# A change to a kernel

A Trainium2 kernel in raw Bass. Each change is traced through the code before it is run; then its result is given, and at the end why.

## The inputs

From the reference program:

~~~python
kernel_name = 'mk_recurrent_d1_jaxref_r8_f9e0ab'
_drawn_inputs = setup_inputs
def setup_inputs(seed: int=0):
    np.random.seed(seed)
    _w = jnp.asarray
    def _L0_attn_setup():
        import jax, jax.numpy as jnp
        import numpy as np
        B, S, D, H = (2, 256, 128, 16)
        HD = D // H
        key = jax.random.key(seed)
        ks = jax.random.split(key, 5)
        x = jax.random.normal(ks[0], (B, S, D), dtype=jnp.float32)
        qk_w = jax.random.normal(ks[1], (D, 2 * D), dtype=jnp.float32) * 0.02
        qk_b = jnp.zeros((2 * D,), dtype=jnp.float32)
        v_w = jax.random.normal(ks[2], (D, D), dtype=jnp.float32) * 0.02
        cproj_w = jax.random.normal(ks[3], (D, D), dtype=jnp.float32) * 0.02
        resid_gain = jnp.ones((1, H, 1, 1), dtype=jnp.float32)
        skip_gain = jnp.ones((1, H, 1, 1), dtype=jnp.float32)
        centre_gain = jnp.ones((1, H, 1, 1), dtype=jnp.float32)
        return {'x': x, 'qk_w': qk_w, 'qk_b': qk_b, 'v_w': v_w, 'cproj_w': cproj_w, 'resid_gain': resid_gain, 'skip_gain': skip_gain, 'centre_gain': centre_gain}
    _L0_attn_in = _L0_attn_setup()
    def _L0_ffn_setup():
        import jax, jax.numpy as jnp
        import numpy as np
        CAPACITY_FACTOR = 1.25
        key = jax.random.key(seed)
        k1, k2, k3, k4 = jax.random.split(key, 4)
        B, S, D, E, H = (2, 256, 128, 16, 512)
        inputs = jax.random.normal(k1, (B, S, D), dtype=jnp.float32)
        gate_w = jax.random.normal(k2, (E, D), dtype=jnp.float32) / np.float32(np.sqrt(D))
        w1 = jax.random.normal(k3, (E, D, H), dtype=jnp.float32) / np.float32(np.sqrt(D))
        w2 = jax.random.normal(k4, (E, H, D), dtype=jnp.float32) / np.float32(np.sqrt(H))
        return {'inputs': inputs, 'gate_w': gate_w, 'w1': w1, 'w2': w2}
    _L0_ffn_in = _L0_ffn_setup()
    _d = {'L0_attn_x': _L0_attn_in['x'], 'L0_attn_qk_w': _L0_attn_in['qk_w'], 'L0_attn_qk_b': _L0_attn_in['qk_b'], 'L0_attn_v_w': _L0_attn_in['v_w'], 'L0_attn_cproj_w': _L0_attn_in['cproj_w'], 'L0_attn_resid_gain': _L0_attn_in['resid_gain'], 'L0_attn_skip_gain': _L0_attn_in['skip_gain'], 'L0_attn_centre_gain': _L0_attn_in['centre_gain'], 'L0_ffn_gate_w': _L0_ffn_in['gate_w'], 'L0_ffn_w1': _L0_ffn_in['w1'], 'L0_ffn_w2': _L0_ffn_in['w2']}
    _x0 = _d['L0_attn_x']
    _d['L0_attn_x'] = jax.random.normal(jax.random.fold_in(jax.random.key(seed), 1), (4, 512, 128), dtype=_x0.dtype)
    del _x0
    return _d
def setup_inputs(seed=0):
    import zlib
    import numpy as np
    out = dict(_drawn_inputs(seed))
    spreads = {'L0_attn_qk_b': (0.0, 0.8),
     'L0_attn_resid_gain': (1.0, 0.6),
     'L0_attn_skip_gain': (1.0, 0.6),
     'L0_attn_centre_gain': (1.0, 0.6)}
    factors = {'L0_attn_qk_w': 8.0,
     'L0_attn_v_w': 8.0,
     'L0_attn_cproj_w': 8.0,
     'L0_ffn_gate_w': 8.0,
     'L0_ffn_w1': 8.0,
     'L0_ffn_w2': 8.0}
    for name, (base, spread) in spreads.items():
        noise = np.random.default_rng([zlib.crc32(name.encode()), seed]).standard_normal(out[name].shape)
        drawn = base * np.exp(spread * noise) if base else spread * noise
        out[name] = jnp.asarray(drawn.astype(out[name].dtype))
    for name, factor in factors.items():
        out[name] = (out[name] * factor).astype(out[name].dtype)
    return out
~~~

## The kernel

This version passes the check below. Parts that the changes do not touch are left out, as marked.

~~~python
from contextlib import ExitStack
import numpy as np
import concourse.bass as bass
from concourse import mybir
F32 = mybir.dt.float32
BF16 = mybir.dt.bfloat16
I32 = mybir.dt.int32
U32 = mybir.dt.uint32
ALU = mybir.AluOpType
ACT = mybir.ActivationFunctionType
AX = mybir.AxisListType
P = 128
NEG = -1.0e30
ONE_ONE = float(np.array([0x3F803F80], np.uint32).view(np.float32)[0])
DROPPED = 1.0e6
def attention_moe_block(nc, x, qk_w, qk_b, v_w, cproj_w, resid_gain, skip_gain, centre_gain, gate_w, w1, w2, out):
    B, S, D = x.shape
    H = resid_gain.shape[1]
    HD = D // H
    E, _, F = w1.shape
    T = B * S
    CAP = int(1.25 * T / E)
    NT = T // P
    QT = S // P
    G = 4
    NG = H // G
    FC = F // P
    SLOTS = E * CAP
    SB = SLOTS // P
    PAIRS = 6
    R = PAIRS * HD
    MR = R + 3
    S1N = 2 * G + G // 2 + 1
    S2N = 2 * G + G // 2
    VB = (NT + 2) // 3
    WR = 3
    PART_PAIRS = ((0, 0), (0, 1), (1, 0), (1, 1), (0, 2), (2, 0))
    SCALE = float(HD) ** -0.5
    assert D == P and S == 4 * P and HD == 8 and H == 16 and SLOTS % P == 0
    K = B * NG
    LAG = 2
    STAGES = range(-LAG, K)
    SILU_AT = 13
    tasks = {}
    def place(kind, arg, stage, step):
        tasks.setdefault((stage, step), []).append((kind, arg))
    V_AHEAD = VB
    for i in range(V_AHEAD, VB):
        place("v", i, -2, i + 1)
    place("route_a", 0, -2, 2)
    place("route_b", 0, -2, 5)
    place("qk", 1, 0, 3)
    place("qk_low", 1, 0, 4)
    place("place", 1, 0, 4)
    for b in range(2, B):
        place("qk", b, (b - 1) * NG - 1, 3)
        place("qk_low", b, (b - 1) * NG - 1, 4)
        place("place", b, (b - 1) * NG, 4)
    for k in range(K):
        place("maxT", k, k - 1, 1)
        place("max_low", k, k - 1, 2)
    for k in range(1, K):
        for kb, step in enumerate((0, 2, 4, 5)):
# ... lines 64 to 72 left out
    for stage, n in zip(range(3, 9), (3, 3, 3, 3, 2, 2)):
        for j in range(n):
            e = at - 3
            at += 1
            step = j * 8 // n
            place("hid", (e, 0), stage, step)
            place("hid", (e, 1), stage, step + 1)
            place("res", e, stage, step + 3)
    for i in range(SB // 4):
        place("resT", i, 9, 1 + i)
    GATHER_AT = {10: range(0, NT // 2), 11: range(NT // 2, NT)}
    place("attT", 0, SILU_AT, ("late", 4))
    place("proj", 0, SILU_AT, ("late", 8))
    for b in range(1, B - 1):
        place("attT", b, K - 3 + b, 3)
        place("proj", b, K - 3 + b, 7)
    def stage_order(k):
        order, late = [], []
        for i in range(S1N):
            if k >= 0 and i < S2N:
                order.append(("s2", i))
            if k + LAG < K:
                (late if k == SILU_AT else order).append(("s1", i))
            order += tasks.get((k, i), ())
            late += tasks.get((k, ("late", i)), ())
        if k == SILU_AT:
            order.append(("silu", 0))
        return order + late
    orders = {k: stage_order(k) for k in STAGES}
    uses = ["columns", "xT0", "q0", "k0"] + [f"xT{b}" for b in range(1, B)] + [f"v{i}" for i in range(V_AHEAD)]
    for k in STAGES:
        for kind, arg in orders[k]:
# ... lines 105 to 114 left out
    with ExitStack() as ctx:
        def sb(name, shape, dt=F32):
            return ctx.enter_context(nc.sbuf_tensor(name, shape, dt))
        def sem(name):
            return ctx.enter_context(nc.semaphore(name))
        def dram(name, shape, dt):
            return nc.dram_tensor(name, shape, dt, kind="Internal").ap()
        max_rows = dram("max_rows", [K, 3, G, S], BF16)
        slot_rows = dram("slot_rows", [SLOTS, D], F32)
# ... lines 124 to 126 left out
        probs = sb("probs", [P, 2, S2N, S])
        x_sb = sb("x_sb", [P, NT, D])
        xn = sb("xn", [P, NT, D])
        fg = xn
# ... lines 131 to 137 left out
        parts = sb("parts", [P, 2, 3, S], BF16)
        rest = sb("rest", [P, 2, S])
# ... lines 140 to 158 left out
        before = sb("before", [P, P], BF16)
# ... lines 160 to 163 left out
        mv = sb("mv", [P, NT, 2])
        rstd = sb("rstd", [P, 4, NT])
        lg = sb("lg", [P, NT, E])
        rt = oT_sb[:, :, :].rearrange("p a t -> p (a t)")[:, 0:3 * NT * E].rearrange("p (a t e) -> p a t e", a=3, t=NT)
        rtc = sb("rtc", [P, 8, NT])
        onehot = sb("onehot", [P, NT, E], BF16)
        ev = sb("ev", [P, E])
        idx = sb("idx", [P, NT], I32)
# ... lines 172 to 181 left out
        def bank(name):
            return ctx.enter_context(nc.psum_tensor(name, [P, 512], F32))
# ... lines 184 to 205 left out
        rstd_ready = sem("rstd_ready")
        xn_ready = [sem(f"xn_ready{b}") for b in range(B)]
# ... lines 208 to 211 left out
        mid_ready = sem("mid_ready")
        lo_ready = sem("lo_ready")
# ... lines 214 to 219 left out
        gate_exp_ready = sem("gate_exp_ready")
        prob_ready = sem("prob_ready")
        idx_ready = sem("idx_ready")
        slots_cleared = sem("slots_cleared")
        scattered = sem("scattered")
        slots_loaded = sem("slots_loaded")
        w_ring = [sem(f"w_ring{i}") for i in range(WR)]
        results_stored = sem("results_stored")
        fg_cleared = sem("fg_cleared")
        gathered = sem("gathered")
        silu_ready = sem("silu_ready")
        s1_full = sem("s1_full")
        s1_free = sem("s1_free")
        s2_full = sem("s2_full")
        s2_free = sem("s2_free")
        masked = sem("masked")
        weighed = sem("weighed")
        o_copied = sem("o_copied")
        nm_hi_ready = sem("nm_hi_ready")
        nm_mid_ready = sem("nm_mid_ready")
        nm_lo_ready = sem("nm_lo_ready")
        max_stored = [sem(f"max_stored{i}") for i in range(2)]
        max_placed = [sem(f"max_placed{i}") for i in range(2)]
        cum_gain_step = sem("cum_gain_step")
        skip_ready = sem("skip_ready")
        base_ready = sem("base_ready")
        norm_step = sem("norm_step")
        attn_ready = sem("attn_ready")
        gated_ready = sem("gated_ready")
        y_ready = sem("y_ready")
        y_stored = [sem(f"y_stored{i}") for i in range(2)]
        def take(name):
            n = use_of[name]
            if n >= 2:
                nc.tensor.wait_ge(mi_free[n % 2], n // 2)
            return mi_bank[n % 2]
        def full(name):
            return mi_full[use_of[name] % 2]
        def free(name):
            return mi_free[use_of[name] % 2]
        def wait_full(eng, name):
            eng.wait_ge(full(name), use_of[name] // 2 + 1)
            return mi_bank[use_of[name] % 2]
        def wait_free(eng, name):
            eng.wait_ge(free(name), use_of[name] // 2 + 1)
        def wait_x_turned(eng, b):
            wait_free(eng, f"xT{b}")
        def placed_dmas(b):
            return PAIRS + (1 if b >= 2 else 0)
        def query_blocks(g, i):
            if i < 2 * G:
                return [(g * G + i % G, QT - 1 - i // G)]
            if i < S1N - 1:
                return [(g * G + 2 * (i - 2 * G) + j, 1) for j in range(2)]
            return [(g * G + j, 0) for j in range(G)]
        def normalise_x(eng, engine, b):
            eng.wait_ge(rstd_ready, 2 if b else 1)
            for t in range(b * QT, (b + 1) * QT):
                ins = engine.tensor_scalar(xn[:, t, :], x_sb[:, t, :], mv[:, t, 0:1], rstd[:, 0, t:t + 1],
                                           ALU.subtract, ALU.mult)
            ins.then_inc(xn_ready[b], 1)
        block = ctx.enter_context(nc.Block())
        @block.sync
        def _(sp):
            for b in range(B):
                sp.dma_start(x_sb[:, b * QT:(b + 1) * QT, :], x[b].rearrange("(t p) d -> p t d", p=P))\
                    .then_inc(x_loaded[b], 16)
            sp.dma_start(wvg[:, 0:D], v_w).then_inc(wv_loaded, 16)
            sp.dma_start(wc[:, :], cproj_w).then_inc(wc_loaded, 16)
            for i, gain in enumerate((resid_gain, skip_gain, centre_gain)):
                sp.dma_start(gains[:, i, :], gain.rearrange("a h b c -> (a b c) h").to_broadcast([P, H]))\
                    .then_inc(gains_loaded, 16)
            by_part = parts[:, :, :, :].rearrange("p i c t -> p (i c) t")
            def place_parts(b):
                par = b % 2
                if b >= 2:
                    sp.wait_ge(s2_full, (b - 1) * NG * S2N)
                    sp.dma_start(qs[R:MR, par], qs[64:64 + MR - R, par]).then_inc(parts_placed[b], 16)
                else:
                    sp.wait_ge(q_filled[b], 1)
                    sp.wait_ge(k_filled, b + 1)
                for row, (cq, ck) in enumerate(PART_PAIRS):
                    if row == 0:
                        sp.wait_ge(hi_ready, 2 * b + 2)
                    elif row == 1:
                        sp.wait_ge(mid_ready, 2 * b + 2)
                    elif row == 4:
                        sp.wait_ge(lo_ready, 2 * b + 2)
                    rows = slice(row * HD, (row + 1) * HD)
                    sp.dma_start(stack[rows, par], by_part[:, cq:4 + ck:3 + ck - cq, :]).then_inc(parts_placed[b], 16)
            def load_expert(e):
                if e >= WR:
                    wait_full(sp, f"res{e - WR}")
                sp.dma_start(w1_sb[:, e % WR, :], w1[e]).then_inc(w_ring[e % WR], 16)
                sp.dma_start(w2_sb[:, e % WR], w2[e].rearrange("(c p) d -> p c d", p=P)).then_inc(w_ring[e % WR], 16)
            def place_max(k):
                sp.wait_ge(nm_lo_ready, k + 1)
                b, g = divmod(k, NG)
                sp.dma_start(max_rows[k].rearrange("c h (t q) -> (h t) c q", q=P), negm[:, k % 2]).then_inc(max_stored[k % 2], 16)
                sp.wait_ge(max_stored[k % 2], 16 * (k // 2 + 1))
                sp.dma_start(stack[R:MR, b % 2, g * G:(g + 1) * G, 0, :], max_rows[k]).then_inc(max_placed[k % 2], 16)
            def store_y(b):
                sp.wait_ge(y_ready, b + 1)
                sp.dma_start(out[b].rearrange("(t p) d -> p t d", p=P),
                             y_sb[:, b % 2, :].rearrange("p (t d) -> p t d", t=QT)).then_inc(y_stored[b % 2], 16)
            place_parts(0)
            sp.wait_ge(slots_filled, 1)
            sp.dma_start(slot_rows.rearrange("(k p) d -> p k d", p=P), slot_sb[:, :, :]).then_inc(slots_cleared, 16)
            for e in range(WR):
                load_expert(e)
            for k in STAGES:
                for kind, arg in orders[k]:
# ... lines 332 to 335 left out
                    elif kind == "slots_load":
                        sp.wait_ge(scattered, 16 * NT)
                        sp.dma_start(slot_sb[:, :, :], slot_rows.rearrange("(k p) d -> p k d", p=P))\
                            .then_inc(slots_loaded, 16)
                    elif kind == "res" and arg + WR < E:
                        load_expert(arg + WR)
                    elif kind == "resT" and arg == SB // 4 - 1:
                        for i in range(SB // 4):
                            wait_free(sp, f"resT{i}")
                        sp.dma_start(result_rows.rearrange("(k p) d -> p k d", p=P), slot_sb[:, :, :])\
                            .then_inc(results_stored, 16)
                    elif kind == "proj":
                        store_y(arg)
# ... lines 349 to 352 left out
        def _(pool):
            nc.gpsimd.memset(identf[:, :], 0.0).then_inc(const_step, 1)
            nc.gpsimd.memset(onesf[:, :], 1.0).then_inc(const_step, 1)
            nc.gpsimd.memset(onesb[:, :], 1.0).then_inc(const_step, 1)
            nc.gpsimd.memset(maskneg[:, :], 0.0).then_inc(const_step, 1)
            pool.wait_ge(const_step, 4)
            nc.gpsimd.affine_select(out=identf[:, :], in_=identf[:, :], compare_op=ALU.not_equal, fill=1.0,
                                    base=0, pattern=[[-1, P]], channel_multiplier=1).then_inc(const_step, 1)
            nc.gpsimd.affine_select(out=maskneg[:, :], in_=maskneg[:, :], compare_op=ALU.is_ge, fill=NEG,
                                    base=0, pattern=[[-1, P]], channel_multiplier=1)
            pool.wait_ge(const_step, 5)
            nc.gpsimd.tensor_copy(identb[:, :], identf[:, :]).then_inc(consts_ready, 1)
            nc.gpsimd.memset(ks[:, 0].bitcast(F32), ONE_ONE).then_inc(k_filled, 1)
            nc.gpsimd.memset(qs[:, 0].bitcast(F32), 0.0).then_inc(q_filled[0], 1)
            nc.gpsimd.affine_select(out=before[:, :], in_=onesb[:, :], compare_op=ALU.is_gt, fill=0.0,
                                    base=0, pattern=[[1, P]], channel_multiplier=-1)
            nc.gpsimd.affine_select(out=upto[:, :], in_=onesf[:, :], compare_op=ALU.is_ge, fill=0.0,
                                    base=0, pattern=[[1, P]], channel_multiplier=-1)
            nc.gpsimd.iota(ev[:, :], [[1, E]], base=-E, channel_multiplier=0,
                           allow_small_or_imprecise_dtypes=True)
            nc.gpsimd.iota(row_i[:, :], [[P, QT]], base=1, channel_multiplier=1).then_inc(consts_ready, 1)
            nc.gpsimd.memset(v_aug[:, :, :, HD:HD + 1], 1.0).then_inc(ones_filled, 1)
            for b in range(2, B):
                normalise_x(pool, nc.gpsimd, b)
            nc.gpsimd.memset(slot_sb[:, :, :], 0.0).then_inc(slots_filled, 1)
            nc.gpsimd.memset(qs[:, 1].bitcast(F32), 0.0).then_inc(q_filled[1], 1)
            nc.gpsimd.memset(ks[:, 1].bitcast(F32), ONE_ONE).then_inc(k_filled, 1)
            def scatter():
                pool.wait_ge(idx_ready, 1)
                pool.wait_ge(slots_cleared, 16)
                for t in range(NT):
                    pool.indirect_dma_start(
                        slot_rows, bass.IndirectOffsetOnAxis(ap=idx[:, t:t + 1].bitcast(U32), axis=0),
                        xn[:, t, :], None, bounds_check=SLOTS - 1, oob_is_err=False).then_inc(scattered, 16)
            def gather(t):
                pool.indirect_dma_start(
                    fg[:, t, :], None, result_rows,
                    bass.IndirectOffsetOnAxis(ap=idx[:, t:t + 1].bitcast(U32), axis=0),
                    bounds_check=SLOTS - 1, oob_is_err=False).then_inc(gathered, 16)
            def prefix_values(b):
                if b == 0:
                    pool.wait_ge(v_ready, VB)
                    pool.wait_ge(gains_loaded, 48)
                else:
                    wait_full(pool, f"cum{b - 1}")
                    if b >= 2:
                        wait_full(pool, f"k{b}")
                va = v_aug[:, b * QT:(b + 1) * QT, :, 0:HD]
                pre = v_pre[:, :, :].rearrange("p t (h d) -> p t h d", h=H)
                nc.gpsimd.tensor_tensor(pre[:, 0], va[:, 0], va[:, 1], ALU.add).then_inc(vpre_ready, 1)
                pool.wait_ge(vpre_ready, 2 * b + 1)
                nc.gpsimd.tensor_tensor(pre[:, 1], pre[:, 0], va[:, 2], ALU.add).then_inc(vpre_ready, 1)
                for t in range(QT):
                    ins = nc.gpsimd.tensor_tensor(
                        attn[:, b * QT + t, :].rearrange("p (h d) -> p h d", h=H), va[:, t],
                        gains[:, 1, :].rearrange("p (h o) -> p h o", o=1).to_broadcast([P, H, HD]), ALU.mult)
                ins.then_inc(skip_ready, 1)
            def mask_probs(k, tokens):
                par = k % 2
                blocks = probs[:, par, :, :].rearrange("p u (c q) -> p (u c) q", q=P)
                for n, first, apart in ((G, 0, QT), (2 * G, G * QT, QT), (2 * G, G * QT + 3, QT), (S2N, 2 * G * QT, 2)):
                    pool.wait_ge(s2_free, k * S2N + n)
                    v = blocks[:, first:first + apart * (G - 1) + 1:apart, :]
                    nc.gpsimd.affine_select(out=v, in_=v, compare_op=ALU.is_ge, fill=0.0, base=0,
                                            pattern=[[0, G], [1, P]], channel_multiplier=-1).then_inc(masked, 1)
                    for t in tokens[:2]:
                        gather(t)
                    tokens = tokens[2:]
            prefix_values(0)
            scatter()
            pool.wait_ge(scattered, 16 * NT)
            nc.gpsimd.memset(fg[:, :, :], 0.0).then_inc(fg_cleared, 1)
            for k in range(K):
                if k % NG == 1 and k // NG + 1 < B:
                    prefix_values(k // NG + 1)
                if k == min(GATHER_AT):
                    pool.wait_ge(fg_cleared, 1)
                    pool.wait_ge(results_stored, 16)
                mask_probs(k, GATHER_AT.get(k, range(0)))
        @block.scalar
        def _(act):
            act.dma_start(wqk_raw, qk_w).then_inc(wqk_loaded, 16)
            act.dma_start(gate_sb[:, :], gate_w).then_inc(small_loaded, 16)
            act.dma_start(brow_raw, qk_b.rearrange("(o n) -> o n", o=1)).then_inc(small_loaded, 16)
            act.wait_ge(const_step, 4)
            nc.scalar.activation(warm[:, :], onesf[:, 0:1], ACT.Sqrt)
            act.wait_ge(small_loaded, 32)
            nc.scalar.activation(brow[:, :, :, :], brow_raw.rearrange("o (i h d) -> o i d h", i=2, h=H), ACT.Copy)\
                .then_inc(brow_turned, 1)
            act.wait_ge(wqk_loaded, 16)
            nc.scalar.activation(wqk[:, :, :, :], wqk_raw.rearrange("p (i h d) -> p i d h", i=2, h=H), ACT.Copy)\
                .then_inc(wqk_turned, 1)
            def deviation(turn):
                act.wait_ge(var_ready, turn + 1)
                ts = slice(turn * QT, NT if turn else QT)
                nc.scalar.activation(rstd[:, 1, ts], rstd[:, 0, ts], ACT.Sqrt).then_inc(std_ready, 1)
            def copy_xT(b):
                m = wait_full(act, f"xT{b}")
                nc.scalar.activation(xnT[b], m[:, :], ACT.Copy).then_inc(free(f"xT{b}"), 1)
            def split_hi(b):
                if b:
                    act.wait_ge(parts_placed[b - 1], 16 * placed_dmas(b - 1))
                else:
                    wait_free(act, "columns")
                for i, n in enumerate("qk"):
                    m = wait_full(act, f"{n}{b}")
                    nc.scalar.activation(parts[:, i, 0, :], m[:, :], ACT.Identity,
                                         bias=bias[:, i:i + 1]).then_inc(hi_ready, 1)
            def split_mid(b):
                for i, n in enumerate("qk"):
                    wait_free(act, f"{n}{b}")
                    nc.scalar.activation(parts[:, i, 1, :], rest[:, i, :], ACT.Copy).then_inc(mid_ready, 1)
            deviation(0)
            m = wait_full(act, "columns")
            nc.scalar.activation(wvg[:, D:D + E], m[:, 0:E], ACT.Copy).then_inc(wvg_ready, 1)
            nc.scalar.activation(bias[:, :], m[:, E:E + 2], ACT.Copy).then_inc(free("columns"), 1)
            deviation(1)
            copy_xT(0)
            split_hi(0)
            split_mid(0)
            for b in range(1, B):
                copy_xT(b)
            act.wait_ge(ones_filled, 1)
            def copy_values(i):
                m = wait_full(act, f"v{i}")
                n = min(3, NT - 3 * i)
                vg = m[:, 0:n * (D + E)].rearrange("p (t c) -> p t c", t=n)
                nc.scalar.activation(v_aug[:, 3 * i:3 * i + n, :, 0:HD],
                                     vg[:, :, 0:D].rearrange("p t (h d) -> p t h d", h=H), ACT.Copy).then_inc(v_ready, 1)
                nc.scalar.activation(lg[:, 3 * i:3 * i + n, :], vg[:, :, D:D + E], ACT.Copy).then_inc(free(f"v{i}"), 1)
            for i in range(V_AHEAD):
                copy_values(i)
            def exponential(k, i):
                n = k * S2N + i
                if i == 0 and k >= 2:
                    act.wait_ge(weighed, k - 1)
                act.wait_ge(s2_full, n + 1)
                nc.scalar.activation(probs[:, k % 2, i, :], s2_bank[n % 3][:, :], ACT.Exp,
                                     scale=SCALE).then_inc(s2_free, 1)
            def copy_o(k):
                act.wait_ge(weighed, k + 1)
                if k >= 2:
                    wait_full(act, f"oT{k - 2}")
                nc.scalar.activation(oT_sb[:, k % 2, :], o_bank[:, :], ACT.Copy).then_inc(o_copied, 1)
            def copy_attT(b):
                m = wait_full(act, f"attT{b}")
                nc.scalar.activation(att_T[:, :], m[:, :], ACT.Copy).then_inc(free(f"attT{b}"), 1)
            def part(k, kind, arg):
# ... lines 501 to 504 left out
                elif kind == "route_a":
                    act.wait_ge(gate_shift_ready, 1)
                    nc.scalar.activation(rt[:, 1], rt[:, 0], ACT.Exp).then_inc(gate_exp_ready, 1)
                elif kind == "qk":
# ... lines 509 to 511 left out
                elif kind == "slotT":
                    m = wait_full(act, f"slotT{arg}")
                    nc.scalar.activation(slot_xT[:, arg * 4 * P:(arg + 1) * 4 * P], m[:, :], ACT.Copy)\
                        .then_inc(free(f"slotT{arg}"), 1)
                elif kind == "hid":
                    e, c = arg
                    m = wait_full(act, f"hid{e}_{c}")
                    nc.scalar.activation(hid[:, e % 2, 2 * c:2 * c + 2, :],
                                         m[:, 0:2 * CAP].rearrange("p (c s) -> p c s", c=2), ACT.Relu)\
# ... lines 521 to 523 left out
                elif kind == "maxT":
                    m = wait_full(act, f"maxT{arg}")
                    if arg >= 2:
                        act.wait_ge(max_stored[arg % 2], 16 * (arg // 2))
                    nc.scalar.activation(negm[:, arg % 2, 0, :], m[0:G * QT, 0:P], ACT.Copy, scale=-1.0)\
                        .then_inc(nm_hi_ready, 1)
                elif kind == "max_low":
                    wait_free(act, f"maxT{arg}")
                    nc.scalar.activation(negm[:, arg % 2, 1, :], mrest[:, :], ACT.Copy).then_inc(nm_mid_ready, 1)
                elif kind == "silu":
                    act.wait_ge(gathered, 16 * NT)
                    act.wait_ge(prob_ready, 1)
                    for t in range(NT):
                        nc.scalar.activation(fg[:, t, :], fg[:, t, :], ACT.Silu, scale=rtc[:, 2, t:t + 1])\
                            .then_inc(silu_ready, 1)
                elif kind == "attT":
                    copy_attT(arg)
            for k in STAGES:
                for kind, arg in orders[k]:
                    part(k, kind, arg)
            copy_o(K - 1)
            copy_attT(B - 1)
        @block.tensor
        def _(pe):
# ... lines 548 to 557 left out
            def turn_x(b):
                pe.wait_ge(xn_ready[b], 1)
                m = take(f"xT{b}")
                for t in range(QT):
                    mm = nc.tensor.transpose(m[:, t * P:(t + 1) * P], xn[:, b * QT + t, :], identf[:, :])
                mm.then_inc(full(f"xT{b}"), 1)
            def project_qk(b):
                for i, n in enumerate("qk"):
                    m = take(f"{n}{b}")
                    wait_x_turned(pe, b)
                    w = wqk[:, i].rearrange("p d h -> p (d h)")
                    nc.tensor.matmul(m[:, :], w, xnT[b], start=True, stop=True)\
                        .then_inc(full(f"{n}{b}"), 1)
# ... lines 571 to 590 left out
            def count_ahead():
                pe.wait_ge(consts_ready, 2)
                pe.wait_ge(onehot_ready, 1)
                m = take("route")
                nc.tensor.matmul(m[:, 0:NT * E], before[:, :], onehot[:, :, :].rearrange("p t e -> p (t e)"),
                                 start=True, stop=False, skip_group_check=True)
                for t in range(NT - 1):
                    n = NT - 1 - t
                    mm = nc.tensor.matmul(m[:, (t + 1) * E:NT * E].rearrange("p (t e) -> p t e", e=E), onesb[:, :],
                                          onehot[:, t:t + 1, :].to_broadcast([P, n, E]), start=False,
                                          stop=(t == NT - 2), skip_group_check=True)
                mm.then_inc(full("route"), 1)
# ... lines 603 to 620 left out
            def scores_by_key(k, i):
# ... lines 622 to 625 left out
                if n >= 3:
                    pe.wait_ge(s2_free, n - 2)
                pt = s2_bank[n % 3]
                h0 = g * G
# ... lines 630 to 639 left out
                mm.then_inc(s2_full, 1)
            def probs_of(par, j, kb):
                if kb == 0:
                    return probs[:, par, j, :]
                if kb == 1:
                    return probs[:, par, G + j, 0:3 * P]
                if kb == 3:
                    return probs[:, par, G + j, 3 * P:4 * P]
                return probs[:, par, 2 * G + j // 2, (j % 2) * 2 * P:(j % 2 + 1) * 2 * P]
            def weigh_values(k, kb):
                b, g = divmod(k, NG)
                pe.wait_ge(s2_free, k * S2N + (G, 2 * G, S2N, 2 * G)[kb])
                pe.wait_ge(masked, 4 * k + (1, 2, 4, 3)[kb])
                if kb == 0:
                    if k == 0:
# ... lines 655 to 663 left out
            def turn_o(k):
                m = take(f"oT{k}")
                pe.wait_ge(o_copied, k + 1)
                for t in range(QT):
                    mm = nc.tensor.transpose(m[:, t * P:(t + 1) * P], oT_sb[:, k % 2, t * P:(t + 1) * P], identf[:, :])
                mm.then_inc(full(f"oT{k}"), 1)
            def sum_values(b):
                m = take(f"cum{b}")
                pe.wait_ge(vpre_ready, 2 * b + 2)
                va = v_aug[:, b * QT:(b + 1) * QT, :, 0:HD].rearrange("p t h d -> p (t h) d")
                nc.tensor.matmul(m[:, :], upto[:, :], va, start=True, stop=False, skip_group_check=True)
                nc.tensor.matmul(m[:, P:2 * P], onesf[:, :], va[:, 0:H, :], start=False, stop=False,
                                 skip_group_check=True)
                nc.tensor.matmul(m[:, 2 * P:4 * P], onesf[:, :], v_pre[:, :, :].rearrange("p t d -> p (t d)"),
                                 start=False, stop=True, skip_group_check=True).then_inc(full(f"cum{b}"), 1)
            def turn_max(k):
                m = take(f"maxT{k}")
                pe.wait_ge(s1_free, (k + 1) * S1N)
                nc.tensor.transpose(m[0:G * QT, 0:P], mx[:, k % 2].rearrange("p h t -> p (h t)"), identf[:, :])\
                    .then_inc(full(f"maxT{k}"), 1)
            def turn_blocks(name, source, at):
                m = take(name)
                for j in range(4):
                    mm = nc.tensor.transpose(m[:, j * P:(j + 1) * P], source(at + j), identf[:, :])
                mm.then_inc(full(name), 1)
# ... lines 689 to 701 left out
            def expert_result(e):
                m = take(f"res{e}")
                for c in range(2):
                    wait_free(pe, f"hid{e}_{c}")
                for c in range(FC):
                    mm = nc.tensor.matmul(m[:, 0:CAP], w2_sb[:, e % WR, c, :], hid[:, e % 2, c, :],
                                          start=(c == 0), stop=(c == FC - 1))
                mm.then_inc(full(f"res{e}"), 1)
            def turn_attn(b):
                m = take(f"attT{b}")
                pe.wait_ge(attn_ready, (b + 1) * NG)
                for t in range(QT):
                    mm = nc.tensor.transpose(m[:, t * P:(t + 1) * P], attn[:, b * QT + t, :], identf[:, :])
                mm.then_inc(full(f"attT{b}"), 1)
            def project_attn(b):
                m = take(f"proj{b}")
                wait_free(pe, f"attT{b}")
                if b == 0:
                    pe.wait_ge(wc_loaded, 16)
                for t in range(QT):
                    mm = nc.tensor.matmul(m[:, t * P:(t + 1) * P], att_T[:, t * P:(t + 1) * P], wc[:, :],
                                          start=True, stop=True, skip_group_check=True)
                mm.then_inc(full(f"proj{b}"), 1)
# ... lines 725 to 768 left out
        def _(dve):
            ln = [0]
            def ln_count(ins):
                ln[0] += 1
                ins.then_inc(ln_step, 1)
                return ln[0]
            def deviations(batches):
                tiles = range(batches[0] * QT, (batches[-1] + 1) * QT)
                ts = slice(tiles[0], tiles[-1] + 1)
                for t in tiles:
                    if t % QT == 0:
                        dve.wait_ge(x_loaded[t // QT], 16)
                    n = ln_count(nc.vector.bn_stats(stats[:, t, :], x_sb[:, t, :]))
                first = n - len(tiles) + 1
                for j, t in enumerate(tiles):
                    dve.wait_ge(ln_step, first + j)
                    n = ln_count(nc.vector.bn_aggr(mv[:, t, :], stats[:, t, :]))
                dve.wait_ge(ln_step, n)
                turn = 0 if batches[0] == 0 else 1
                nc.vector.tensor_scalar(rstd[:, 0, ts], mv[:, ts, 1], 1e-5, None, ALU.add).then_inc(var_ready, 1)
                dve.wait_ge(std_ready, turn + 1)
                n = ln_count(nc.vector.reciprocal(rstd[:, 2, ts], rstd[:, 1, ts]))
                dve.wait_ge(ln_step, n)
                n = ln_count(nc.vector.tensor_tensor(rstd[:, 1, ts], rstd[:, 2, ts], rstd[:, 2, ts], ALU.mult))
                dve.wait_ge(ln_step, n)
                n = ln_count(nc.vector.tensor_tensor(rstd[:, 3, ts], rstd[:, 1, ts], rstd[:, 0, ts], ALU.mult))
                dve.wait_ge(ln_step, n)
                n = ln_count(nc.vector.tensor_scalar(rstd[:, 1, ts], rstd[:, 3, ts], -0.5, 1.5, ALU.mult, ALU.add))
                dve.wait_ge(ln_step, n)
                nc.vector.tensor_tensor(rstd[:, 0, ts], rstd[:, 2, ts], rstd[:, 1, ts], ALU.mult).then_inc(rstd_ready, 1)
            def split_rest(b):
                for i, n in enumerate("qk"):
                    m = wait_full(dve, f"{n}{b}")
                    dve.wait_ge(hi_ready, 2 * b + i + 1)
                    nc.vector.scalar_tensor_tensor(out=rest[:, i, :], in0=m[:, :], scalar=bias[:, i:i + 1],
                                                   in1=parts[:, i, 0, :], op0=ALU.add, op1=ALU.subtract)\
                        .then_inc(free(f"{n}{b}"), 1)
            def split_lo(b):
                for i in range(2):
                    dve.wait_ge(mid_ready, 2 * b + i + 1)
                    nc.vector.tensor_tensor(parts[:, i, 2, :], rest[:, i, :], parts[:, i, 1, :], ALU.subtract)\
                        .then_inc(lo_ready, 1)
            deviations(range(1))
            normalise_x(dve, nc.vector, 0)
            deviations(range(1, B))
            normalise_x(dve, nc.vector, 1)
            split_rest(0)
            split_lo(0)
            nc.vector.memset(o_bank[:, :], 0.0).then_inc(o_filled, 1)
            steps = [0]
            def step(ins):
                steps[0] += 1
                ins.then_inc(route_step, 1)
                dve.wait_ge(route_step, steps[0])
            def by_token(v):
                return v.rearrange("p (t o) -> p t o", o=1).to_broadcast([P, NT, E])
            def by_expert(v):
                return v.rearrange("p (o e) -> p o e", o=1).to_broadcast([P, NT, E])
# ... lines 827 to 840 left out
            def number_slots():
                dve.wait_ge(gate_exp_ready, 1)
                step(nc.vector.tensor_reduce(rtc[:, 4, :], rt[:, 1], AX.X, ALU.add))
                nc.vector.reciprocal(rtc[:, 2, :], rtc[:, 4, :]).then_inc(prob_ready, 1)
                dve.wait_ge(onehot_ready, 1)
                m = wait_full(dve, "route")
                nc.vector.tensor_tensor(rt[:, 2], m[:, 0:NT * E].rearrange("p (t e) -> p t e", e=E), onehot[:, :, :],
                                        ALU.mult).then_inc(free("route"), 1)
                wait_free(dve, "route")
                step(nc.vector.tensor_reduce(rtc[:, 5, :], rt[:, 2], AX.X, ALU.add))
                step(nc.vector.tensor_scalar(rtc[:, 6, :], rtc[:, 5, :], float(CAP), DROPPED, ALU.is_ge, ALU.mult))
                step(nc.vector.scalar_tensor_tensor(out=rtc[:, 7, :], in0=rtc[:, 3, :], scalar=float(CAP),
                                                    in1=rtc[:, 5, :], op0=ALU.mult, op1=ALU.add))
                step(nc.vector.tensor_tensor(rtc[:, 5, :], rtc[:, 7, :], rtc[:, 6, :], ALU.add))
                nc.vector.tensor_scalar(idx[:, :], rtc[:, 5, :], float(E * CAP), None, ALU.add).then_inc(idx_ready, 1)
                dve.wait_ge(gains_loaded, 48)
                nc.vector.tensor_copy(inv_row[:, 0, :], row_i[:, :]).then_inc(cum_gain_step, 1)
                dve.wait_ge(cum_gain_step, 1)
                nc.vector.reciprocal(inv_row[:, 1, :], inv_row[:, 0, :]).then_inc(cum_gain_step, 1)
                dve.wait_ge(cum_gain_step, 2)
                nc.vector.tensor_tensor(cum_gain[:, :, :],
                                        inv_row[:, 1, :].rearrange("p (t o) -> p t o", o=1).to_broadcast([P, QT, H]),
                                        gains[:, 2, :].rearrange("p (o h) -> p o h", o=1).to_broadcast([P, QT, H]),
                                        ALU.mult).then_inc(cum_gain_step, 1)
            def row_maxima(k, i):
                n = k * S1N + i
                dve.wait_ge(s1_full, n + 1)
                blocks = query_blocks(0, i)
                w = (blocks[0][1] + 1) * P
                h0, qt = blocks[0]
                c = len(blocks)
                nc.vector.tensor_reduce(mx[:, k % 2, h0:h0 + c, qt], s1_bank[n % 2][:, 0:c * w].rearrange("p (c w) -> p c w", c=c),
                                        AX.X, ALU.max).then_inc(s1_free, 1)
            def normalise(k):
# ... lines 875 to 879 left out
                gain = gains[:, 0, g * G:(g + 1) * G].rearrange("p (o j) -> p o j", o=1).to_broadcast([P, QT, G])
                nc.vector.tensor_tensor(recg[:, :, :], rec[:, :, :], gain, ALU.mult).then_inc(norm_step, 1)
                dve.wait_ge(norm_step, 2 * k + 2)
                weight = recg[:, :, :].rearrange("p t (j o) -> p t j o", o=1).to_broadcast([P, QT, G, HD])
                nc.vector.tensor_tensor(onorm[:, :, :, :], ov[:, :, :, 0:HD], weight, ALU.mult).then_inc(free(f"oT{k}"), 1)
                wait_free(dve, f"oT{k}")
                if g == 0:
# ... lines 887 to 889 left out
            def take_off_means(b):
# ... lines 891 to 894 left out
                nc.vector.tensor_tensor(cum_part[:, :, :, :].rearrange("p t h d -> p (t h) d"),
                                        m[:, :].rearrange("p (n d) -> p n d", d=HD), gain, ALU.mult)\
                    .then_inc(free(f"cum{b}"), 1)
                wait_free(dve, f"cum{b}")
                dve.wait_ge(skip_ready, b + 1)
                av = attn[:, b * QT:(b + 1) * QT, :].rearrange("p t d -> p (t d)")
                nc.vector.tensor_tensor(av, av, cum_part[:, :, :, :].rearrange("p t h d -> p (t h d)"), ALU.subtract)\
                    .then_inc(base_ready, 1)
            def finish(b):
                m = wait_full(dve, f"proj{b}")
                dve.wait_ge(silu_ready, NT)
                if b >= 2:
                    dve.wait_ge(y_stored[b % 2], 16 * (b // 2))
                fv = fg[:, b * QT:(b + 1) * QT, :].rearrange("p t d -> p (t d)")
                nc.vector.tensor_tensor(y_sb[:, b % 2, :], m[:, :], fv, ALU.mult).then_inc(free(f"proj{b}"), 1)
                wait_free(dve, f"proj{b}")
                xv = x_sb[:, b * QT:(b + 1) * QT, :].rearrange("p t d -> p (t d)")
                nc.vector.tensor_tensor(y_sb[:, b % 2, :], y_sb[:, b % 2, :], xv, ALU.add).then_inc(y_ready, 1)
            def part(k, kind, arg):
                if kind == "s1":
                    row_maxima(k + LAG, arg)
                elif kind == "route_a":
                    choose_experts()
                elif kind == "route_b":
                    number_slots()
                elif kind == "qk":
                    split_rest(arg)
                elif kind == "qk_low":
                    split_lo(arg)
                elif kind == "res":
                    m = wait_full(dve, f"res{arg}")
                    nc.vector.tensor_copy(slot_xT[:, arg * CAP:(arg + 1) * CAP], m[:, 0:CAP]).then_inc(free(f"res{arg}"), 1)
                elif kind == "resT":
                    m = wait_full(dve, f"resT{arg}")
                    nc.vector.tensor_copy(slot_sb[:, 4 * arg:4 * arg + 4, :].rearrange("p k d -> p (k d)"), m[:, :])\
                        .then_inc(free(f"resT{arg}"), 1)
                elif kind == "oT":
                    normalise(arg)
# ... lines 933 to 951 left out
_INS = ["L0_attn_x", "L0_attn_qk_w", "L0_attn_qk_b", "L0_attn_v_w", "L0_attn_cproj_w", "L0_attn_resid_gain",
        "L0_attn_skip_gain", "L0_attn_centre_gain", "L0_ffn_gate_w", "L0_ffn_w1", "L0_ffn_w2"]
def kernel(**inputs):
# ... lines 955 to 960 left out
    for name in _INS:
        a = _np.ascontiguousarray(inputs[name])
        arrays[f"in_{name}"] = a
        args.append(nc.dram_tensor(f"in_{name}", a.shape, _mybir.dt.from_np(a.dtype), kind="ExternalInput").ap())
    shape = inputs["L0_attn_x"].shape
    args.append(nc.dram_tensor("out_0", shape, _mybir.dt.float32, kind="ExternalOutput").ap())
# ... lines 967 to 970 left out
~~~

## The check

Each version is built for the chip and then run in the instruction-level simulator with its race detector on. The run must end, and the outputs must be finite and agree with the reference within bounds. A version can fail by a data race, a semaphore race, a deadlock, NaN or inf, wrong values, a read of memory that it has not written, or a refusal by the build. The simulator fills memory that was never written with NaN and refuses most reads of bytes that still belong to an earlier tile. The race detector takes semaphore waits and drains, with what follows from them, as order. Queue order serves between TensorE's matmuls and transposes, except in the row-tile case below; on another engine it does not order a compute instruction's write after an earlier compute instruction's read, whatever the distance. It also counts as data races, when nothing orders them, two engines on one PSUM bank and 32-partition quadrant, reads included; two matmuls from different row tiles of one tiling mode into one bank and quadrant; and two Pool instructions in which different Q7 cores both read or both write the same 16 partitions, the cores being counted from each operand's start partition. A wait on an engine's compute instruction covers its earlier compute instructions. Most reads of SBUF or PSUM bytes last written under another tensor's name are refused, padding included.

## Change 1, to the kernel above

~~~diff
--- before.py
+++ after.py
@@ -47,8 +47,11 @@
     V_AHEAD = VB
     for i in range(V_AHEAD, VB):
         place("v", i, -2, i + 1)
+    place("prefix", 0, -2, 0)
     place("route_a", 0, -2, 2)
     place("route_b", 0, -2, 5)
+    for t in range(NT):
+        place("scatter", t, *divmod(-2 * S1N + 9 + t, S1N))
     place("qk", 1, 0, 3)
     place("qk_low", 1, 0, 4)
     place("place", 1, 0, 4)
@@ -80,7 +83,13 @@
             place("res", e, stage, step + 3)
     for i in range(SB // 4):
         place("resT", i, 9, 1 + i)
-    GATHER_AT = {10: range(0, NT // 2), 11: range(NT // 2, NT)}
+    place("clear", 0, 2, 9)
+    for t in range(NT):
+        place("gather", t, *divmod(10 * S1N + 11 * t // 8, S1N))
+    for b in range(B):
+        place("gate", b, 12, 2 * b + 1)
+        if b:
+            place("prefix", b, (b - 1) * NG + 1, 0)
     place("attT", 0, SILU_AT, ("late", 4))
     place("proj", 0, SILU_AT, ("late", 8))
     for b in range(1, B - 1):
@@ -245,7 +254,7 @@
         base_ready = sem("base_ready")
         norm_step = sem("norm_step")
         attn_ready = sem("attn_ready")
-        gated_ready = sem("gated_ready")
+        gated = sem("gated")
         y_ready = sem("y_ready")
         y_stored = [sem(f"y_stored{i}") for i in range(2)]
         def take(name):
@@ -272,12 +281,11 @@
             if i < S1N - 1:
                 return [(g * G + 2 * (i - 2 * G) + j, 1) for j in range(2)]
             return [(g * G + j, 0) for j in range(G)]
-        def normalise_x(eng, engine, b):
-            eng.wait_ge(rstd_ready, 2 if b else 1)
-            for t in range(b * QT, (b + 1) * QT):
-                ins = engine.tensor_scalar(xn[:, t, :], x_sb[:, t, :], mv[:, t, 0:1], rstd[:, 0, t:t + 1],
-                                           ALU.subtract, ALU.mult)
-            ins.then_inc(xn_ready[b], 1)
+        def split_lo(eng, engine, b):
+            for i in range(2):
+                eng.wait_ge(mid_ready, 2 * b + i + 1)
+                engine.tensor_tensor(parts[:, i, 2, :], rest[:, i, :], parts[:, i, 1, :], ALU.subtract)\
+                    .then_inc(lo_ready, 1)
         block = ctx.enter_context(nc.Block())
         @block.sync
         def _(sp):
@@ -372,19 +380,20 @@
                            allow_small_or_imprecise_dtypes=True)
             nc.gpsimd.iota(row_i[:, :], [[P, QT]], base=1, channel_multiplier=1).then_inc(consts_ready, 1)
             nc.gpsimd.memset(v_aug[:, :, :, HD:HD + 1], 1.0).then_inc(ones_filled, 1)
-            for b in range(2, B):
-                normalise_x(pool, nc.gpsimd, b)
             nc.gpsimd.memset(slot_sb[:, :, :], 0.0).then_inc(slots_filled, 1)
             nc.gpsimd.memset(qs[:, 1].bitcast(F32), 0.0).then_inc(q_filled[1], 1)
             nc.gpsimd.memset(ks[:, 1].bitcast(F32), ONE_ONE).then_inc(k_filled, 1)
-            def scatter():
-                pool.wait_ge(idx_ready, 1)
-                pool.wait_ge(slots_cleared, 16)
-                for t in range(NT):
-                    pool.indirect_dma_start(
-                        slot_rows, bass.IndirectOffsetOnAxis(ap=idx[:, t:t + 1].bitcast(U32), axis=0),
-                        xn[:, t, :], None, bounds_check=SLOTS - 1, oob_is_err=False).then_inc(scattered, 16)
+            def scatter(t):
+                if t == 0:
+                    pool.wait_ge(idx_ready, 1)
+                    pool.wait_ge(slots_cleared, 16)
+                pool.indirect_dma_start(
+                    slot_rows, bass.IndirectOffsetOnAxis(ap=idx[:, t:t + 1].bitcast(U32), axis=0),
+                    xn[:, t, :], None, bounds_check=SLOTS - 1, oob_is_err=False).then_inc(scattered, 16)
             def gather(t):
+                if t == 0:
+                    pool.wait_ge(fg_cleared, 1)
+                    pool.wait_ge(results_stored, 16)
                 pool.indirect_dma_start(
                     fg[:, t, :], None, result_rows,
                     bass.IndirectOffsetOnAxis(ap=idx[:, t:t + 1].bitcast(U32), axis=0),
@@ -407,28 +416,38 @@
                         attn[:, b * QT + t, :].rearrange("p (h d) -> p h d", h=H), va[:, t],
                         gains[:, 1, :].rearrange("p (h o) -> p h o", o=1).to_broadcast([P, H, HD]), ALU.mult)
                 ins.then_inc(skip_ready, 1)
-            def mask_probs(k, tokens):
-                par = k % 2
-                blocks = probs[:, par, :, :].rearrange("p u (c q) -> p (u c) q", q=P)
+            def mask_probs(k, bank):
+                blocks = probs[:, k % 2, :, :].rearrange("p u (c q) -> p (u c) q", q=P)
                 for n, first, apart in ((G, 0, QT), (2 * G, G * QT, QT), (2 * G, G * QT + 3, QT), (S2N, 2 * G * QT, 2)):
-                    pool.wait_ge(s2_free, k * S2N + n)
-                    v = blocks[:, first:first + apart * (G - 1) + 1:apart, :]
-                    nc.gpsimd.affine_select(out=v, in_=v, compare_op=ALU.is_ge, fill=0.0, base=0,
-                                            pattern=[[0, G], [1, P]], channel_multiplier=-1).then_inc(masked, 1)
-                    for t in tokens[:2]:
-                        gather(t)
-                    tokens = tokens[2:]
-            prefix_values(0)
-            scatter()
-            pool.wait_ge(scattered, 16 * NT)
-            nc.gpsimd.memset(fg[:, :, :], 0.0).then_inc(fg_cleared, 1)
-            for k in range(K):
-                if k % NG == 1 and k // NG + 1 < B:
-                    prefix_values(k // NG + 1)
-                if k == min(GATHER_AT):
-                    pool.wait_ge(fg_cleared, 1)
-                    pool.wait_ge(results_stored, 16)
-                mask_probs(k, GATHER_AT.get(k, range(0)))
+                    if n == bank + 1:
+                        pool.wait_ge(s2_free, k * S2N + n)
+                        v = blocks[:, first:first + apart * (G - 1) + 1:apart, :]
+                        nc.gpsimd.affine_select(out=v, in_=v, compare_op=ALU.is_ge, fill=0.0, base=0,
+                                                pattern=[[0, G], [1, P]], channel_multiplier=-1).then_inc(masked, 1)
+            def gate(b):
+                pool.wait_ge(gathered, 16 * (b + 1) * QT)
+                if b == 0:
+                    pool.wait_ge(prob_ready, 1)
+                v = fg[:, b * QT:(b + 1) * QT, :]
+                weight = rtc[:, 2, b * QT:(b + 1) * QT].rearrange("p (t o) -> p t o", o=1).to_broadcast([P, QT, D])
+                nc.gpsimd.tensor_tensor(v, v, weight, ALU.mult).then_inc(gated, 1)
+            for k in STAGES:
+                for kind, arg in orders[k]:
+                    if kind == "s2":
+                        mask_probs(k, arg)
+                    elif kind == "qk_low":
+                        split_lo(pool, nc.gpsimd, arg)
+                    elif kind == "prefix":
+                        prefix_values(arg)
+                    elif kind == "scatter":
+                        scatter(arg)
+                    elif kind == "clear":
+                        pool.wait_ge(scattered, 16 * NT)
+                        nc.gpsimd.memset(fg[:, :, :], 0.0).then_inc(fg_cleared, 1)
+                    elif kind == "gather":
+                        gather(arg)
+                    elif kind == "gate":
+                        gate(arg)
         @block.scalar
         def _(act):
             act.dma_start(wqk_raw, qk_w).then_inc(wqk_loaded, 16)
@@ -466,8 +485,8 @@
             m = wait_full(act, "columns")
             nc.scalar.activation(wvg[:, D:D + E], m[:, 0:E], ACT.Copy).then_inc(wvg_ready, 1)
             nc.scalar.activation(bias[:, :], m[:, E:E + 2], ACT.Copy).then_inc(free("columns"), 1)
+            copy_xT(0)
             deviation(1)
-            copy_xT(0)
             split_hi(0)
             split_mid(0)
             for b in range(1, B):
@@ -531,10 +550,9 @@
                     wait_free(act, f"maxT{arg}")
                     nc.scalar.activation(negm[:, arg % 2, 1, :], mrest[:, :], ACT.Copy).then_inc(nm_mid_ready, 1)
                 elif kind == "silu":
-                    act.wait_ge(gathered, 16 * NT)
-                    act.wait_ge(prob_ready, 1)
-                    for t in range(NT):
-                        nc.scalar.activation(fg[:, t, :], fg[:, t, :], ACT.Silu, scale=rtc[:, 2, t:t + 1])\
+                    for b in range(B):
+                        act.wait_ge(gated, b + 1)
+                        nc.scalar.activation(fg[:, b * QT:(b + 1) * QT, :], fg[:, b * QT:(b + 1) * QT, :], ACT.Silu)\
                             .then_inc(silu_ready, 1)
                 elif kind == "attT":
                     copy_attT(arg)
@@ -803,17 +821,20 @@
                     nc.vector.scalar_tensor_tensor(out=rest[:, i, :], in0=m[:, :], scalar=bias[:, i:i + 1],
                                                    in1=parts[:, i, 0, :], op0=ALU.add, op1=ALU.subtract)\
                         .then_inc(free(f"{n}{b}"), 1)
-            def split_lo(b):
-                for i in range(2):
-                    dve.wait_ge(mid_ready, 2 * b + i + 1)
-                    nc.vector.tensor_tensor(parts[:, i, 2, :], rest[:, i, :], parts[:, i, 1, :], ALU.subtract)\
-                        .then_inc(lo_ready, 1)
+            def normalise_x(b):
+                dve.wait_ge(rstd_ready, 2 if b else 1)
+                for t in range(b * QT, (b + 1) * QT):
+                    ins = nc.vector.tensor_scalar(xn[:, t, :], x_sb[:, t, :], mv[:, t, 0:1], rstd[:, 0, t:t + 1],
+                                                  ALU.subtract, ALU.mult)
+                ins.then_inc(xn_ready[b], 1)
             deviations(range(1))
-            normalise_x(dve, nc.vector, 0)
+            normalise_x(0)
             deviations(range(1, B))
-            normalise_x(dve, nc.vector, 1)
             split_rest(0)
-            split_lo(0)
+            normalise_x(1)
+            split_lo(dve, nc.vector, 0)
+            for b in range(2, B):
+                normalise_x(b)
             nc.vector.memset(o_bank[:, :], 0.0).then_inc(o_filled, 1)
             steps = [0]
             def step(ins):
@@ -902,7 +923,7 @@
                     .then_inc(base_ready, 1)
             def finish(b):
                 m = wait_full(dve, f"proj{b}")
-                dve.wait_ge(silu_ready, NT)
+                dve.wait_ge(silu_ready, b + 1)
                 if b >= 2:
                     dve.wait_ge(y_stored[b % 2], 16 * (b // 2))
                 fv = fg[:, b * QT:(b + 1) * QT, :].rearrange("p t d -> p (t d)")
@@ -919,8 +940,6 @@
                     number_slots()
                 elif kind == "qk":
                     split_rest(arg)
-                elif kind == "qk_low":
-                    split_lo(arg)
                 elif kind == "res":
                     m = wait_full(dve, f"res{arg}")
                     nc.vector.tensor_copy(slot_xT[:, arg * CAP:(arg + 1) * CAP], m[:, 0:CAP]).then_inc(free(f"res{arg}"), 1)
~~~

### Trace

**Step 1. The hunks.** Constants: B=4, NT=16, QT=4, S1N=11, S2N=10, K=16, NG=4, CAP=160, SLOTS=2560.
- H1: places `prefix` 0 at (-2,0) and `scatter` t at `divmod(-13+t, 11)`.
- H2: drops `GATHER_AT`; places `clear` at (2,9), `gather` t at `divmod(110+11t//8, 11)`, `gate` b at (12, 2b+1), `prefix` b at ((b-1)·4+1, 0).
- H3: renames `gated_ready` to `gated`.
- H4: `split_lo` becomes shared; touches `parts`, `rest`, `mid_ready`, `lo_ready`.
- H5: Pool no longer normalises b=2,3; `scatter` and `gather` work per token, with waits at t=0.
- H6: `mask_probs` works per bank; new `gate(b)` on `fg`, `rtc[:, 2]`, `gathered`, `prob_ready`, `gated`; Pool walks `orders`.
- H7: ACT runs `copy_xT(0)` before `deviation(1)`.
- H8: Silu runs per batch, waits on `gated`, and `silu_ready` ends at 4.
- H9: DVE normalises all batches in a new order.
- H10: `finish` waits for `silu_ready >= b+1`.
- H11: DVE drops `qk_low`.

**Step 2. Placements.** Scatter t=0 lands at (-2,9), t=1 at (-2,10), t=2 at (-1,0), t=12 at (-1,10), t=13 at (0,0) and t=15 at (0,2). Gather t=0 lands at (10,0), t=3 at (10,4), t=7 at (10,9), t=8 at (11,0) and t=15 at 130, which is (11,9). Gates land at (12,1), (12,3), (12,5), (12,7). Every step lies in `range(S1N)`, so `stage_order` picks each task up. The handling of the new kinds in `uses` and in the other engines' `part` lies partly in lines left out.

**Step 3. The wait in `gate(b)`.** Writers: 16 indirect DMAs, each `fg[:, t, :]` with `.then_inc(gathered, 16)`, all on one semaphore. Pool issues them in stages 10 and 11. Only t=0 waits, on `fg_cleared` and `results_stored`. No wait on `gathered` stands between them.

The old consumer was `act.wait_ge(gathered, 16 * NT)`, which is 256. Only the complete set of increments reaches that value. The new consumer is `pool.wait_ge(gathered, 16 * (b + 1) * QT)`, which gives 64, 128, 192 and 256 for b=0..3.

Does 64 mean that gathers 0 to 3 have landed? When Pool reaches (12,1), all 16 gathers are issued and none has been waited on. The Trainium skill, "DMA: Bandwidth & Descriptors", states that with SWDGE each of the 16 engines posts its own +1, that nothing orders DMAs across the engines, and that when DMAs in flight share a semaphore a later DMA's early completions can fill the count. So 64 can be made of increments from gathers 8 to 11.

Does another wait close it? The waits Pool makes between gather 0 and gate 0's `tensor_tensor`, apart from the one on `gathered`, are `s2_free` in `mask_probs`, `mid_ready` if `qk_low` 3 falls there, and `prob_ready`. Each comes from ACT or DVE. ACT's wait on `gathered` is removed by H8, and no printed line on another engine waits on it. The waits at 64, 128 and 192 can therefore be met by different sets of increments. Behind the wait, `tensor_tensor(v, v, weight)` reads and writes `fg[:, 0:4, :]` with no proven order after the gathers. The wait executes before that access.

**Step 4. Start-up order, H7 and H9.** DVE: `deviations(range(1))` raises `var_ready` to 1 and waits for `std_ready` 1, which ACT's `deviation(0)` gives. Then `normalise_x(0)` raises `xn_ready[0]`, and PE's `turn_x(0)` feeds `copy_xT(0)`. None of this needs `deviation(1)`. Next `deviations(range(1, B))` raises `var_ready` to 2, and ACT answers after `copy_xT(0)`.

`split_rest(0)` waits for `hi_ready` 1 and 2 from `split_hi(0)`, which needs q0 and k0. In `uses` these are positions 2 and 3, ahead of xT1 to xT3, so they do not depend on `normalise_x(1)`. `split_lo` 0 waits for `mid_ready` from `split_mid(0)`, which waits on the frees from `split_rest(0)`. The chain has no cycle, taking PE's order as that of `uses`; those PE lines are left out.

`normalise_x(b)` keeps `wait_ge(rstd_ready, 2 if b else 1)`, which orders the reads of `rstd` and `mv`. The `x_sb` loads were waited on by DVE itself in `deviations`.

**Step 5. Scatter reads `xn` for b=2,3, now written by DVE.** `scatter(0)` waits for `idx_ready`, raised by a later DVE instruction in `number_slots`. A wait on an engine's compute instruction covers its earlier compute instructions, so all `xn` writes are ordered. The later scatters follow that wait on Pool's queue. `slots_cleared` is a single DMA waited at its full 16. `route_b` at (-2,5) does not depend on the scatters.

**Step 6. `clear` at (2,9).** `wait_ge(scattered, 256)` is the full count. Is the memset ordered after PE's reads of `xn` in `turn_x`? `idx_ready` follows `wait_full(dve, "route")`, a PE matmul later than those transposes. The memset follows DVE's writes through the same wait. `gather(0)` still waits for `fg_cleared`. Could Pool's later scatter stall SP's `slots_load`? The last scatter is at (0,2); the placement of `slots_load` is left out.

**Step 7. `split_lo` on Pool for b≥1.** The operands `rest`, `parts` are in SBUF, all starting at partition 0, so each Q7 core works on its own 16 partitions and no PSUM is touched. Reads follow `mid_ready` 2b+i+1. ACT raises it after `wait_free` on DVE's write of `rest`.

Is the next write to `rest[:, i]` by `split_rest(b+1)` ordered after Pool's read? It waits for `hi_ready`. `split_hi(b+1)` waits for `parts_placed[b]` at full count, and those DMAs include rows 4 and 5, issued after `lo_ready >= 2b+2`. That chain closes it, and it also covers the overwrite of `parts[:, i, 2]`. `lo_ready` goes 1,2 from DVE and 3,4 from Pool. Pool's increments follow `mid_ready` 3, which follows `parts_placed[0]` and so `lo_ready` 2; the count is unambiguous.

**Step 8. `mask_probs` per bank.** Bank 3 gives n=4, one mask. Bank 7 gives n=8, two masks. Bank 9 gives n=10, one mask. That is four per stage in the old order, so `masked` at 4k+(1,2,4,3) holds. At `qk_low` 1 (0,4), Pool waits on ACT work at the same position in the shared order, so no cycle is seen.

**Step 9. `prefix`.** b=1,2,3 fall at stages 1, 5 and 9, as `k % NG == 1` gave. They now come after ("s2",0), for which Pool does nothing. The waits inside are unchanged.

**Step 10. Values, Silu and `finish`.** Silu(fg·p) equals the old activation with `scale=p`. `rtc[:, 2]` is read after `prob_ready` 1 at b=0. `gated` and `silu_ready` each rise by one from a single engine, and `finish(b)` at b+1 matches Silu b. Gates in stage 12 precede Silu in stage 13. The broadcast operand has the form already used in `prefix_values`, SBUF only.

**Step 11. Forecast.** The start-up, scatter, split and mask changes close on printed lines. The fault is step 3: `wait_ge(gathered, 64)` at (12,1) on a semaphore with 256 pending from 16 unordered DMAs. It is structural and stands on every schedule. The data race on `fg[:, 0:4, :]` follows from it and comes later. The run is expected to fail with a semaphore race on `gathered`, with a data race on `fg` as the second possibility.

Verdict before the run: it fails with a semaphore race (chance of passing: 6 in 100).

### Result

The version failed with a semaphore race.

~~~text
SemaphoreRace: Pool (I-505) waits for semaphore $155 gathered >= 64, which can be met by Pool (I-442) (incremented it to 16), Pool (I-445) (incremented it to 32), Pool (I-448) (incremented it to 48), Pool (I-453) (incremented it to 64) and also by Pool (I-488) (incremented it to 208), Pool (I-491) (incremented it to 224), Pool (I-498) (incremented it to 240), Pool (I-503) (incremented it to 256): on hardware the wait may pass after either.
~~~

## Why change 1 failed

Another version passed the same check. Against the failing version:

~~~diff
--- before.py
+++ after.py
@@ -235,7 +235,7 @@
         w_ring = [sem(f"w_ring{i}") for i in range(WR)]
         results_stored = sem("results_stored")
         fg_cleared = sem("fg_cleared")
-        gathered = sem("gathered")
+        gathered = [sem(f"gathered{b}") for b in range(B)]
         silu_ready = sem("silu_ready")
         s1_full = sem("s1_full")
         s1_free = sem("s1_free")
@@ -397,7 +397,7 @@
                 pool.indirect_dma_start(
                     fg[:, t, :], None, result_rows,
                     bass.IndirectOffsetOnAxis(ap=idx[:, t:t + 1].bitcast(U32), axis=0),
-                    bounds_check=SLOTS - 1, oob_is_err=False).then_inc(gathered, 16)
+                    bounds_check=SLOTS - 1, oob_is_err=False).then_inc(gathered[t // QT], 16)
             def prefix_values(b):
                 if b == 0:
                     pool.wait_ge(v_ready, VB)
@@ -425,7 +425,7 @@
                         nc.gpsimd.affine_select(out=v, in_=v, compare_op=ALU.is_ge, fill=0.0, base=0,
                                                 pattern=[[0, G], [1, P]], channel_multiplier=-1).then_inc(masked, 1)
             def gate(b):
-                pool.wait_ge(gathered, 16 * (b + 1) * QT)
+                pool.wait_ge(gathered[b], 16 * QT)
                 if b == 0:
                     pool.wait_ge(prob_ready, 1)
                 v = fg[:, b * QT:(b + 1) * QT, :]
~~~

All 16 gathers end in `.then_inc(gathered, 16)` on one semaphore. Pool issues them in stages 10 and 11 with no wait on `gathered` between them. `gate(0)` at (12,1) then runs `pool.wait_ge(gathered, 16 * (b + 1) * QT)`, which is 64 for b=0. This is I-505 in the message. It names four increments reaching 16 to 64 (likely gathers 0 to 3) and four reaching 208 to 256 (likely gathers 12 to 15); either set meets the wait.

The rule comes from the message and from the Trainium skill, "DMA: Bandwidth & Descriptors": nothing orders DMAs across the 16 engines, and when DMAs in flight share a semaphore, a later one's early completions can fill the count. The original kernel shared the semaphore too, but `act.wait_ge(gathered, 16 * NT)` waited for 256, which only all 16 gathers reach.

The repair gives each batch its own semaphore, increments `gathered[t // QT]` and waits for `16 * QT`. Each semaphore receives four gathers, 4 × 16 = 64, so the wait is its full count. That is a cure.

A chip is exposed as well (not run): `gate(0)` could scale `fg[:, 0:4, :]` before its gathers land, and a late gather would overwrite the scaled rows.

The trace in hindsight. Step 3 decided it: "64, 128, 192 and 256" against the old wait of 256, with all 16 gathers issued beforehand. Its example set, gathers 8 to 11, differs from the set in the message but also sums to 64.

Steps 2, 4 and 6 rested on left-out lines: the handling of the new kinds, PE's order and the placement of `slots_load`. The passing version leaves those lines unchanged, which settles these doubts for the simulator. The second fault named, the race on `fg[:, 0:4, :]`, is absent from the passing version, since `gathered[b]` at 64 orders `gate(b)` after its four gathers.

To carry over. When a change splits one wait on a DMA semaphore into per-batch waits, count every DMA on that semaphore that may be in flight at each wait. The value waited for must count all of their increments, except those ordered after the wait or after the increments that it counts, or each batch needs its own semaphore.
